# A change to a kernel

A Trainium2 kernel in Tile for eight cores. Each change is traced through the code before it is run; then its result is given, and at the end why.

## The inputs

From the reference program:

~~~python
kernel_name = 'mk_cond_seq_d1_seqx_r2_18eb6f'
_drawn_inputs = setup_float32
def setup_float32(seed: int=0):
    np.random.seed(seed)
    _w = jnp.asarray
    def _rec_inputs():
        import jax
        import jax.numpy as jnp
        _rk = jax.random.key(0)
        x = -0.0003929 + 0.9999 * jax.random.normal(jax.random.fold_in(_rk, 1), (8, 512, 512), jnp.float32)
        _lenS = 512 - jax.random.randint(jax.random.fold_in(_rk, 7), (8,), 0, max(1, 512 // 4) + 1, jnp.int32)
        _lenS2 = 512 - jax.random.randint(jax.random.fold_in(_rk, 8), (8,), 0, max(1, 512 // 4) + 1, jnp.int32)
        cond_256 = -0.0209273 + 1.04763 * jax.random.normal(jax.random.fold_in(_rk, 11), (8, 128), jnp.float32)
        return (x, cond_256)
    x, cond_256 = _rec_inputs()
    def _L0_cond_setup():
        import jax, jax.numpy as jnp
        import numpy as np
        EPS = 1e-06
        def act_quant(x):
            scale = 127.0 / jnp.clip(jnp.max(jnp.abs(x), axis=-1, keepdims=True), 1e-05, None)
            return jnp.clip(jnp.round(x * scale), -128.0, 127.0) / scale
        def weight_quant(w):
            scale = 1.0 / jnp.clip(jnp.mean(jnp.abs(w)), 1e-05, None)
            return jnp.clip(jnp.round(w * scale), -1.0, 1.0) / scale
        key = jax.random.key(0)
        k0, k1, k2, k3, k4 = jax.random.split(key, 5)
        B, S, D, FF, C = (4, 2048, 512, 2048, 128)
        return {'x': jax.random.normal(k0, (B, S, D), jnp.float32), 'cond': jax.random.normal(k1, (B, C), jnp.float32), 'norm_w': jax.random.normal(k2, (D, C), jnp.float32) * 0.02, 'up_w': jax.random.normal(k3, (2 * FF, D), jnp.float32) * 0.02, 'down_w': jax.random.normal(k4, (D, FF), jnp.float32) * 0.02}
    _L0_cond_all = _L0_cond_setup()
    _L0_cond_in = {k: v for k, v in _L0_cond_all.items() if k in ('norm_w', 'up_w', 'down_w')}
    del _L0_cond_all
    return {'x': x, 'cond_256': cond_256, 'L0_cond_norm_w': _L0_cond_in['norm_w'], 'L0_cond_up_w': _L0_cond_in['up_w'], 'L0_cond_down_w': _L0_cond_in['down_w']}
def setup_float32(seed=0):
    import zlib
    import numpy as np
    out = dict(_drawn_inputs(seed))
    spreads = {}
    factors = {}
    for name, (base, spread) in spreads.items():
        noise = np.random.default_rng([zlib.crc32(name.encode()), seed]).standard_normal(out[name].shape)
        drawn = base * np.exp(spread * noise) if base else spread * noise
        out[name] = jnp.asarray(drawn.astype(out[name].dtype))
    for name, factor in factors.items():
        out[name] = (out[name] * factor).astype(out[name].dtype)
    return out
def setup_inputs():
    return {k: jnp.asarray(v).astype(jnp.bfloat16) for k, v in setup_float32(0).items()}
~~~

## The kernel

This version passes the check below.

~~~python
from concourse import bass, mybir
from concourse.masks import make_identity
ACT = mybir.ActivationFunctionType
OP = mybir.AluOpType
AX = mybir.AxisListType
ENG = mybir.EngineType
BF16 = mybir.dt.bfloat16
FP16 = mybir.dt.float16
FP32 = mybir.dt.float32
I16 = mybir.dt.int16
ALL = ("core_a", "core_b", "hbm")
P = 128
NT = 4
KT = 4
MAGIC = 1536.0
def input_shard_spec():
    return {
        "x": (ALL, None, None),
        "cond_256": (ALL, None),
        "L0_cond_up_w": (ALL, None),
        "L0_cond_down_w": (None, ALL),
    }
def kernel(tc, ins, outs):
    nc = tc.nc
    x, cond = ins["x"], ins["cond_256"]
    nw, up, down = ins["L0_cond_norm_w"], ins["L0_cond_up_w"], ins["L0_cond_down_w"]
    out = outs[0]
    groups = [list(range(8))]
    engines = {ENG.PE, ENG.DVE, ENG.Activation, ENG.Pool, ENG.SP}
    with (
        tc.sbuf_pool(name="const", bufs=1) as cp,
        tc.sbuf_pool(name="work", bufs=3) as wp,
        tc.psum_pool(name="ps", bufs=2) as pp,
    ):
        up0a = cp.tile([P, 8, 2, 128], BF16, name="up0a")
        up0b = cp.tile([P, 8, 2, 128], BF16, name="up0b")
        upT = [None] + [cp.tile([P, 8, KT, 128], BF16, name=f"upT{i}") for i in range(1, 4)]
        dnT = cp.tile([P, 8, 2, 512], FP16, name="dnT")
        stat = cp.tile([P, 8], FP32, name="stat")
        pieces = [(0, 0, 512), (1, 0, 512), (2, 0, 512), (3, 0, 256), (3, 256, 256)]
        yg = [cp.tile([P, 8, w], BF16, name=f"yg{i}") for i, (_, _, w) in enumerate(pieces)]
        with (
            tc.collective(
                replica_groups=groups,
                shared_outs=[t[:] for t in (up0a, up0b, *upT[1:], dnT, stat, *yg)],
                sems=7 + len(pieces),
            ) as cc,
            tc.manual_schedule(engines=engines),
        ):
            s_up, s_up0b = cc.sems[0:4], cc.sems[4]
            s_stat, s_dn, s_y = cc.sems[5], cc.sems[6], cc.sems[7:]
            def bcast(dst, src, sem):
                inc = cc.remote_dma_broadcast_einops(
                    dst, src, remote_sem=sem, repeat="R p f -> S p R f"
                )
                trig = cc.last_trigger
                cc.wait_inc(sem, inc, acquire=[dst])
                return trig
            x_sb = cp.tile([P, NT, 512], BF16, name="x_sb")
            up_sb = cp.tile([P, 4, 512], BF16, name="up_sb")
            dn_sb = cp.tile([P, 4, 256], BF16, name="dn_sb")
            nw_sb = cp.tile([P, KT, 128], BF16, name="nw_sb")
            cond_sb = cp.tile([P, 128], BF16, name="cond_sb")
            upr = up[:, :].rearrange("(f p) d -> p f d", p=P)
            xr = x[0].rearrange("(g p) d -> p g d", p=P)
            nc.sync.dma_start(out=up_sb[:, 0:1], in_=upr[:, 0:1])
            nc.scalar.dma_start(out=x_sb[:, 0:1], in_=xr[:, 0:1])
            nc.sync.dma_start(out=cond_sb[:], in_=cond[0:1, :].to_broadcast([P, 128]))
            nc.scalar.dma_start(out=nw_sb[:], in_=nw[:, :].rearrange("(p k) c -> p k c", k=KT))
            nc.sync.dma_start(out=x_sb[:, 1:2], in_=xr[:, 1:2])
            nc.sync.dma_start(out=up_sb[:, 1:2], in_=upr[:, 1:2])
            nc.sync.dma_start(out=up_sb[:, 2:3], in_=upr[:, 2:3])
            warm = cp.tile([P, 512], BF16, name="warm")
            nc.vector.memset(warm[:], 0.5)
            ident = cp.tile([P, P], BF16, name="ident")
            make_identity(nc, ident[:])
            ident_h = cp.tile([P, P], FP16, name="ident_h")
            nc.vector.tensor_copy(ident_h[:], ident[:])
            ident_f = cp.tile([P, P], FP32, name="ident_f")
            nc.vector.tensor_copy(ident_f[:], ident[:])
            ones = cp.tile([P, P], FP32, name="ones")
            nc.vector.memset(ones[:], 1.0)
            def warmup(n):
                wt = pp.tile([P, 512], FP32, name="po")
                for i in range(n):
                    nc.tensor.matmul(wt[:], warm[:, 0:128], warm[:], start=True, stop=True)
            eps = cp.tile([P, 1], FP32, name="eps")
            nc.vector.memset(eps[:], 1e-6)
            pre = cp.tile([P, 1], FP32, name="pre")
            nc.scalar.activation(pre[:], eps[:], ACT.Sqrt)
            upk = up_sb[:].rearrange("p f (c k) -> p f k c", k=KT)
            mine = [cp.tile([P, KT, 128], BF16, name=f"mineU{f}") for f in range(4)]
            tps = [None] * 4
            def up_transpose(f):
                tps[f] = pp.tile([P, KT, 128], BF16, name="tp")
                for k in range(KT):
                    nc.tensor.transpose(tps[f][:, k], upk[:, f, k], ident[:])
            def up_send(f, eng, sem, k0=0, k1=KT, dst=None):
                op = nc.scalar.copy if eng is nc.scalar else nc.vector.tensor_copy
                ev = op(mine[f][:, k0:k1], tps[f][:, k0:k1])
                dst = upT[f] if dst is None else dst
                bcast(
                    dst[:].rearrange("p r k c -> p r (k c)"),
                    mine[f][:, k0:k1].rearrange("p k c -> p (k c)"),
                    sem,
                )
                return ev
            def after(dma, ev):
                tc.add_manual_dep(
                    dma.ins, ev.ins.name,
                    mybir.DependencyInfo(mybir.DependencyClass.Sync, mybir.DependencyReason.DATA),
                    reason="leave the DMA engines to the weight broadcasts",
                )
            ss = cp.tile([P, NT], FP32, name="ss")
            rstd = cp.tile([P, NT], FP32, name="rstd")
            cs = cp.tile([P, KT], FP32, name="cs")
            hT = cp.tile([P, KT, NT, 128], BF16, name="hT")
            def ssq(g):
                sq = wp.tile([P, 512], BF16, name="sq")
                nc.scalar.activation(sq[:], x_sb[:, g], ACT.Square, accum_out=ss[:, g:g + 1])
            neg_half = cp.tile([P, 2], FP32, name="neg_half")
            nc.vector.memset(neg_half[:], -0.5)
            rms = cp.tile([P, NT], FP32, name="rms")
            xns = [None] * NT
            def rstd_act(g):
                sl = slice(g, g + 1)
                nc.scalar.activation(rms[:, sl], ss[:, sl], ACT.Sqrt, bias=eps[:], scale=1.0 / 512)
                nc.vector.reciprocal(rstd[:, sl], rms[:, sl])
            def rstd_pool(sl):
                nc.vector.tensor_scalar(rms[:, sl], ss[:, sl], 1.0 / 512, 1e-6, OP.mult, OP.add)
                nc.gpsimd.tensor_tensor(rstd[:, sl], rms[:, sl], neg_half[:], OP.pow)
            def xnorm(g):
                xns[g] = wp.tile([P, 512], BF16, name="xn")
                nc.vector.tensor_scalar(xns[g][:], x_sb[:, g], rstd[:, g:g + 1], None, OP.mult)
            def col_scale(k):
                junk = wp.tile([P, 128], FP32, name="junk")
                nc.vector.tensor_tensor_reduce(
                    out=junk[:], in0=nw_sb[:, k], in1=cond_sb[:], op0=OP.mult, op1=OP.add,
                    scale=1.0, scalar=1.0, accum_out=cs[:, k:k + 1],
                )
            xts = [None] * NT
            def x_transpose(g):
                xts[g] = pp.tile([P, KT, 128], BF16, name="tp")
                xk = xns[g][:].rearrange("p (c k) -> p k c", k=KT)
                for k in range(KT):
                    nc.tensor.transpose(xts[g][:, k], xk[:, k], ident[:])
            def x_evac(g, k0=0, k1=KT):
                nc.vector.tensor_tensor(
                    hT[:, k0:k1, g], xts[g][:, k0:k1],
                    cs[:, k0:k1].unsqueeze(2).to_broadcast([P, k1 - k0, 128]), OP.mult
                )
            warmup(4)
            up_transpose(0)
            up_send(0, nc.vector, s_up[0], 0, 2, up0a)
            up_send(0, nc.vector, s_up0b, 2, 4, up0b)
            ssq(0)
            warmup(3)
            col_scale(0)
            col_scale(1)
            rstd_act(0)
            xnorm(0)
            col_scale(2)
            col_scale(3)
            x_transpose(0)
            x_evac(0, 0, 2)
            x_evac(0, 2, 4)
            ssq(1)
            rstd_act(1)
            xnorm(1)
            up_transpose(1)
            ev1 = up_send(1, nc.scalar, s_up[1])
            nc.scalar.activation(pre[:], eps[:], ACT.Gelu)
            after(nc.sync.dma_start(out=up_sb[:, 3:4], in_=upr[:, 3:4]), ev1)
            asum = cp.tile([P, 1], FP32, name="asum")
            junk2 = cp.tile([P, 1024], BF16, name="junk2")
            def dn_abs():
                nc.scalar.activation(
                    junk2[:], dn_sb[:].rearrange("p f c -> p (f c)"), ACT.Abs, accum_out=asum[:]
                )
                bcast(stat[:].rearrange("p (r f) -> p r f", f=1), asum[:], s_stat)
            mean = cp.tile([P, 1], FP32, name="mean")
            dq = cp.tile([P, 1024], FP16, name="dq")
            mineD = cp.tile([P, 2, 512], FP16, name="mineD")
            tot1 = cp.tile([P, 1], FP32, name="tot1")
            wsc = cp.tile([P, 1], FP32, name="wsc")
            pms = []
            def dn_total():
                nc.vector.tensor_reduce(out=tot1[:], in_=stat[:], axis=AX.X, op=OP.add)
            def dn_mean():
                pms.append(pp.tile([P, 1], FP32, name="tp"))
                nc.tensor.matmul(pms[0][:], ones[:], tot1[:], start=True, stop=True)
            def dn_quant():
                nc.vector.tensor_scalar(mean[:], pms[0][:], 1.0 / (512 * 2048), 1e-5, OP.mult, OP.max)
                nc.vector.reciprocal(wsc[:], mean[:])
                nc.vector.tensor_scalar(
                    dq[:], dn_sb[:].rearrange("p f c -> p (f c)"), wsc[:], MAGIC, OP.mult, OP.add
                )
                nc.vector.tensor_scalar(dq[:], dq[:], MAGIC + 1, MAGIC - 1, OP.min, OP.max)
            pts = [None] * 2
            def dn_transpose(f):
                pts[f] = pp.tile([P, KT, 128], FP16, name="tp")
                for d in range(4):
                    nc.tensor.transpose(
                        pts[f][:, d], dq[:, d * 256 + f * 128: d * 256 + f * 128 + 128], ident_h[:]
                    )
            def dn_evac(f):
                nc.vector.tensor_scalar(
                    mineD[:, f], pts[f][:].rearrange("p k c -> p (k c)"), -MAGIC, None, OP.add
                )
            def dn_send():
                bcast(
                    dnT[:].rearrange("p r f c -> p r (f c)"),
                    mineD[:].rearrange("p f c -> p (f c)"),
                    s_dn,
                )
            hbuf = [cp.tile([P, 16, 128], BF16, name=f"h{g}") for g in range(NT)]
            qbuf = [cp.tile([P, 16, 128], BF16, name=f"q{g}") for g in range(NT)]
            amax = [cp.tile([P, 512], BF16, name=f"amax{g}") for g in range(NT)]
            def wup(j, r, k):
                if j:
                    return upT[j][:, r, k]
                return up0a[:, r, k] if k < 2 else up0b[:, r, k - 2]
            def up_half(g, j, r0, t, k0=0, k1=KT):
                for r in range(4):
                    for k in range(k0, k1):
                        nc.tensor.matmul(
                            t[:, r], wup(j, r0 + r, k), hT[:, k, g],
                            start=(r == 0 and k == 0), stop=(r == 3 and k == KT - 1),
                        )
            def gated(g, j, gp, vp, mid=None):
                ge = wp.tile([P, 512], FP32, name="ge")
                nc.scalar.activation(ge[:], gp[:].rearrange("p r c -> p (r c)"), ACT.Gelu)
                if mid is not None:
                    mid()
                hq = hbuf[g][:].rearrange("p (r f) c -> p r f c", f=4)[:, :, j]
                nc.vector.tensor_tensor(
                    hq, vp[:], ge[:].rearrange("p (r c) -> p r c", r=4), OP.mult
                )
                am = amax[g]
                ab = am if j == 0 else wp.tile([P, 512], BF16, name="ab")
                nc.vector.tensor_scalar(
                    ab[:].rearrange("p (r c) -> p r c", r=4).bitcast(I16),
                    hq.bitcast(I16), 0x7FFF, None, OP.bitwise_and,
                )
                if j:
                    nc.vector.tensor_tensor(am[:], am[:], ab[:], OP.max)
            def up_tiles():
                return [pp.tile([P, 4, 128], FP32, name=n) for n in ("gp", "vp")]
            def seq(*fs):
                return lambda: [f() for f in fs]
            def up_quad(g, j, pe=None, mid=None):
                gp, vp = up_tiles()
                up_half(g, j, 4, gp)
                if pe is not None:
                    pe()
                up_half(g, j, 0, vp)
                gated(g, j, gp, vp, mid)
            def up_first():
                t0, t1 = up_tiles(), up_tiles()
                up_half(0, 0, 4, t0[0], 0, 2)
                up_half(0, 0, 0, t0[1], 0, 2)
                x_transpose(1)
                x_evac(1)
                up_half(0, 0, 4, t0[0], 2, 4)
                up_half(0, 0, 0, t0[1], 2, 4)
                gated(0, 0, *t0)
                up_transpose(2)
                ev2 = up_send(2, nc.scalar, s_up[2])
                after(nc.sync.dma_start(out=x_sb[:, 2:4], in_=xr[:, 2:4]), ev2)
                nc.sync.dma_start(out=dn_sb[:], in_=down[:, :].rearrange("(f p) d -> p f d", p=P))
                up_half(1, 0, 4, t1[0])
                up_half(1, 0, 0, t1[1])
                gated(1, 0, *t1)
            cdeq = [cp.tile([P, 1], FP32, name=f"cdeq{g}") for g in range(NT)]
            scol = [cp.tile([P, 1], FP32, name=f"scol{g}") for g in range(NT)]
            sbc = [cp.tile([P, 128], FP32, name=f"sbc{g}") for g in range(NT)]
            a1s = [cp.tile([P, 128], BF16, name=f"a1_{g}") for g in range(NT)]
            def fold(g):
                am = amax[g]
                nc.vector.tensor_tensor(am[:, 0:256], am[:, 0:256], am[:, 256:512], OP.max)
                nc.vector.tensor_tensor(a1s[g][:], am[:, 0:128], am[:, 128:256], OP.max)
            cts = [None] * NT
            def col_transpose(g):
                cts[g] = pp.tile([P, 128], BF16, name="tp")
                nc.tensor.transpose(cts[g][:], a1s[g][:], ident[:])
            def col(g):
                a2 = wp.tile([P, 1], FP32, name="a2")
                nc.vector.tensor_reduce(out=a2[:], in_=cts[g][:], axis=AX.X, op=OP.max)
                a3 = wp.tile([P, 1], FP32, name="a3")
                nc.vector.tensor_scalar(a3[:], a2[:], 1e-5, 1.0 / 127.0, OP.max, OP.mult)
                nc.vector.reciprocal(scol[g][:], a3[:])
                nc.vector.tensor_scalar(cdeq[g][:], a3[:], mean[:], None, OP.mult)
            def scale_bc(g):
                t = pp.tile([P, 128], FP32, name="tp")
                nc.tensor.transpose(t[:], scol[g][:].to_broadcast([P, 128]), ident_f[:])
                nc.scalar.copy(sbc[g][:], t[:])
            qis = {}
            def quant(g, j):
                qis[g, j] = wp.tile([P, 4, 128], I16, name="qi")
                nc.vector.tensor_tensor(
                    qis[g, j][:], hbuf[g][:, 4 * j:4 * j + 4],
                    sbc[g][:].unsqueeze(1).to_broadcast([P, 4, 128]), OP.mult,
                )
            def conv(g, j, eng=None):
                op = nc.vector.tensor_copy if eng is nc.vector else nc.scalar.copy
                op(qbuf[g][:, 4 * j:4 * j + 4], qis[g, j][:])
            pos = {}
            def down_mm(g, i0, i1, c0=0, w=512):
                if i0 == 0:
                    pos[g, c0] = pp.tile([P, 512], FP32, name="po")
                po = pos[g, c0]
                for i in range(i0, i1):
                    nc.tensor.matmul(
                        po[:, 0:w], qbuf[g][:, i], dnT[:, i // 2, i % 2, c0:c0 + w],
                        start=(i == 0), stop=(i == 15),
                    )
            def finish(n):
                g, c0, w = pieces[n]
                y = cp.tile([P, w], BF16, name=f"y{n}")
                nc.vector.scalar_tensor_tensor(
                    y[:], pos[g, c0][:, 0:w], cdeq[g][:], x_sb[:, g, c0:c0 + w], OP.mult, OP.add
                )
                bcast(yg[n][:], y[:], s_y[n])
                nc.sync.dma_start(
                    out=out[:, g * 128:(g + 1) * 128, c0:c0 + w].rearrange("r p d -> p r d"),
                    in_=yg[n][:],
                )
            up_first()
            up_quad(0, 1)
            up_quad(1, 1, pe=lambda: up_transpose(3))
            up_send(3, nc.scalar, s_up[3])
            up_quad(0, 2)
            ssq(2)
            ssq(3)
            rstd_pool(slice(2, 4))
            dn_abs()
            up_quad(1, 2)
            xnorm(2)
            xnorm(3)
            up_quad(0, 3, pe=lambda: x_transpose(2), mid=lambda: x_evac(2))
            dn_total()
            fold(0)
            dn_mean()
            dn_quant()
            up_quad(1, 3, pe=lambda: x_transpose(3), mid=lambda: x_evac(3))
            fold(1)
            dn_transpose(0)
            dn_evac(0)
            dn_transpose(1)
            dn_evac(1)
            dn_send()
            up_quad(2, 0, pe=seq(lambda: col_transpose(0), lambda: col_transpose(1)),
                    mid=seq(lambda: col(0), lambda: col(1)))
            up_quad(2, 1, pe=seq(lambda: scale_bc(0), lambda: scale_bc(1)))
            quant(0, 0)
            up_quad(2, 2)
            conv(0, 0)
            quant(0, 1)
            quant(0, 2)
            up_quad(2, 3)
            conv(0, 1)
            conv(0, 2)
            fold(2)
            quant(0, 3)
            up_quad(3, 0)
            conv(0, 3)
            quant(1, 0)
            down_mm(0, 0, 4)
            col_transpose(2)
            down_mm(0, 4, 12)
            conv(1, 0)
            col(2)
            quant(1, 1)
            conv(1, 1)
            scale_bc(2)
            down_mm(0, 12, 16)
            quant(1, 2)
            conv(1, 2)
            quant(1, 3)
            conv(1, 3)
            finish(0)
            up_quad(3, 1)
            quant(2, 0)
            conv(2, 0)
            quant(2, 1)
            conv(2, 1)
            down_mm(1, 0, 16)
            finish(1)
            up_quad(3, 2)
            quant(2, 2)
            up_quad(3, 3)
            conv(2, 2)
            fold(3)
            quant(2, 3)
            conv(2, 3)
            down_mm(2, 0, 6)
            col_transpose(3)
            col(3)
            down_mm(2, 6, 11)
            scale_bc(3)
            down_mm(2, 11, 16)
            quant(3, 0)
            conv(3, 0)
            quant(3, 1)
            conv(3, 1)
            finish(2)
            quant(3, 2)
            conv(3, 2)
            quant(3, 3)
            conv(3, 3, nc.vector)
            down_mm(3, 0, 16, 0, 256)
            finish(3)
            down_mm(3, 0, 16, 256, 256)
            finish(4)
~~~

## The check

Each version is built for the chip and then run in the instruction-level simulator with its race detector on. The run must end, and the outputs must be finite and agree with the reference within bounds. A version can fail by a data race, a semaphore race, a deadlock, NaN or inf, wrong values, a read of memory that it has not written, or a refusal by the build. The simulator fills memory that was never written with NaN and refuses most reads of bytes that still belong to an earlier tile. Tile gives a tile its slot at its first write; tiles of one tag take their slots in the order in which the code first writes them, while other ready work may be reordered; a deadlock over slots is found when the kernel is built.

## Change 1, to the kernel above

~~~diff
--- before.py
+++ after.py
@@ -1,4 +1,5 @@
 from concourse import bass, mybir
+from concourse.libnrt import ArmIdentity, get_dma_mask_from_physical
 from concourse.masks import make_identity
 ACT = mybir.ActivationFunctionType
 OP = mybir.AluOpType
@@ -13,6 +14,17 @@
 NT = 4
 KT = 4
 MAGIC = 1536.0
+ARMS = 512
+def chip_of(arm):
+    first = int(arm) - int(arm) % 8
+    return [ArmIdentity(first + i, n=ARMS) for i in range(8)]
+def root_of(arm):
+    (root,) = [core for core in chip_of(arm) if core.logical % 8 == 0]
+    return root
+def engine_mask(arm, root):
+    return get_dma_mask_from_physical(int(arm) % 128, int(root) % 128)
+def arrivals(root):
+    return sum(engine_mask(core, root).bit_count() for core in chip_of(root))
 def input_shard_spec():
     return {
         "x": (ALL, None, None),
@@ -314,17 +326,30 @@
                         po[:, 0:w], qbuf[g][:, i], dnT[:, i // 2, i % 2, c0:c0 + w],
                         start=(i == 0), stop=(i == 15),
                     )
+            ys = {}
             def finish(n):
                 g, c0, w = pieces[n]
                 y = cp.tile([P, w], BF16, name=f"y{n}")
                 nc.vector.scalar_tensor_tensor(
                     y[:], pos[g, c0][:, 0:w], cdeq[g][:], x_sb[:, g, c0:c0 + w], OP.mult, OP.add
                 )
-                bcast(yg[n][:], y[:], s_y[n])
-                nc.sync.dma_start(
-                    out=out[:, g * 128:(g + 1) * 128, c0:c0 + w].rearrange("r p d -> p r d"),
-                    in_=yg[n][:],
-                )
+                ys[n] = y
+            def collect():
+                for arm in tc.SwitchCoreId([ENG.Pool, ENG.SP], n=ARMS):
+                    rank = arm.logical % 8
+                    root = root_of(arm)
+                    for n, (g, c0, w) in enumerate(pieces):
+                        cc.remote_dma(
+                            yg[n][:, rank], ys[n][:], remote_sem=s_y[n],
+                            pid=root.pa.pnc, routing_id=root.pa.rid,
+                            dma_engine_mask=engine_mask(arm, root),
+                        )
+                        if rank == 0:
+                            cc.wait_inc(s_y[n], arrivals(root), acquire=[yg[n][:]])
+                            nc.sync.dma_start(
+                                out=out[:, g * 128:(g + 1) * 128, c0:c0 + w].rearrange("r p d -> p r d"),
+                                in_=yg[n][:],
+                            )
             up_first()
             up_quad(0, 1)
             up_quad(1, 1, pe=lambda: up_transpose(3))
@@ -412,3 +437,4 @@
             finish(3)
             down_mm(3, 0, 16, 256, 256)
             finish(4)
+            collect()
~~~

### Trace

1. Hunks in order.
 - Import hunk: brings in `ArmIdentity` and `get_dma_mask_from_physical`. No memory is touched.
 - Helper hunk: adds `ARMS = 512`, `chip_of`, `root_of`, `engine_mask` and `arrivals`. This is build-time arithmetic over core identities.
 - `finish` hunk: removes `bcast(yg[n]...)` and the SP `dma_start` to `out`, and stores `y` in `ys[n]`. It touches tiles `y0`..`y4`, `yg0`..`yg4`, semaphores `s_y[0..4]` and the output tensor.
 - `collect` (same hunk): a switch over core identity on Pool and SP, with one `remote_dma` per piece. The wait and the store stand under `if rank == 0`.
 - Last hunk: one call of `collect()` after `finish(4)`.

2. Helper arithmetic. For arm 0, `first = 0 - 0 % 8 = 0`, so the chip is identities 0..7. For arm 13, `first = 8`, giving 8..15. For arm 511, `first = 504`, giving 504..511. `(root,) = [...]` demands exactly one member with `logical % 8 == 0`. If logical numbering permutes cores only inside a chip, each block of eight holds one such member. The body of `ArmIdentity` is not printed, so that mapping is not shown. If it failed, the unpacking would raise at build. `int(root) % 128` reduces 504 to 120, which fits a node of 16 chips with 8 cores each.

3. Shapes of the sends. `yg[n]` is `[P, 8, w]`, so `yg[n][:, rank]` is `[128, w]`, and `ys[n][:]` is `[128, w]`. For n=0, w=512. For n=3 and n=4, w=256. All are BF16. For rank 0 the column is 0, for rank 4 it is 4, for rank 7 it is 7, so the eight senders write disjoint slices of the root's buffer. Partitions sit in dim 0 on both sides, as the Trainium skill's SBUF page requires of an SBUF access. The shapes agree.

4. Do the sends have their data? `ys[n]` is written by `scalar_tensor_tensor` on the vector engine in `finish(n)`. All five finishes precede `collect()` in code: `finish(0)` early, then 1, 2, 3, 4. Tags `y{n}` are distinct in a `bufs=1` pool, so no `y` tile is evicted before its send. The send reads `ys[n][:]` as a named tile, which gives Tile a dependency on the vector write. The first trip (n=0), a middle trip (n=2) and the last (n=4) each have a writer under the same key. No unwritten read appears in the sends.

5. Could `ys` delay the release of PSUM? `pos[g, c0]` is still read inside `finish`, in the place where it was read before. The order of first writes of tag `po` stays: the warm-ups, then `(0,0)`, `(1,0)`, `(2,0)`, `(3,0)`, `(3,256)`. With two slots, `(3,256)` needs the slot of `(2,0)`, whose last reader is `finish(2)`, already earlier. The PSUM cycle is not altered.

6. Semaphore counts. The old code took `inc` from the broadcast and waited for it on every core. Now the root waits for `arrivals(root)`, the sum over the eight cores of the bit count of each mask. With one mark per participating DMA engine, a wait for the full sum fits the Trainium skill's DMA page, which has each engine post its own strongly ordered increment after its data. Each piece has its own `s_y[n]`, used once, so no later send can fill an earlier piece's count. What increment `cc.remote_dma` really posts is not printed. On the seven other ranks no send increments `s_y`, since `pid` and `routing_id` name the root, and no `cc.wait_inc` stands in their arms. The removed broadcasts thus take their waits with them. From the printed arithmetic neither an early pass nor an endless wait follows.

7. Is there a cycle between cores? The root's SP waits for senders whose Pool sends depend on their own vector results. Those results depend on `s_up`, `s_up0b`, `s_stat` and `s_dn`, all unchanged broadcasts that precede `collect`. Pool order in the root arm is send 0, send 1 and so on, and no send depends on a store. Whether the wait sits on SP or on Pool, seven senders never wait for the root's wait or store within this block, so the other cores' counts arrive in any case. If the wait for n=0 sat on Pool behind send 0, the root's own share would already be issued. No hang follows.

8. Could the send into the root's `yg` meet another access? The old stores of `yg` are gone, and the only reader is the root's SP store after `wait_inc(... acquire=[yg[n][:]])`. Columns are disjoint by rank. No crossbar transpose is used, so the skill's hang condition for transposes beside remote writes is absent. Closed by the acquire line.

9. Who writes `out`? The old line stood in `finish` without a condition, so all eight cores stored `out[:, g*128:(g+1)*128, c0:c0+w]` for all eight batches. Now the store stands under `if rank == 0`. Root, n=0: rows 0..127, columns 0..511, all eight `r`. Root, n=2: rows 256..383. Root, n=3 and n=4: rows 384..511, columns 0..255 and 256..511. The root's `out` is complete.

10. The same walk on rank 4: `ys[0]` to `ys[4]` go to the root, `rank == 0` is false, and the arm ends. No other line of the kernel writes `outs[0]`. Ranks 1 through 7 therefore end with an `out` to which nothing was written. Is `out` a buffer shared by the eight cores? `input_shard_spec` splits only inputs and no output sharding is declared. The original made each core receive all eight `y` pieces and store the full tensor, which fits a replicated output with a copy per core. A shared tensor would have had eight unordered stores to the same bytes in the passing version, and no race was reported there. The copies are therefore separate.

11. Consequence: seven copies hold memory that was never written, which the simulator fills with NaN. Whether the check reads every core's copy or only the first is not printed. If it reads only the first, the root's copy is complete and correct by steps 3 to 9. If it reads all, NaN appears in the outputs.

12. Size of the switch: 512 arms with five sends each make 2560 sends on Pool, plus 320 stores in 64 root arms. Only one arm runs. The Trainium skill does not say a limit on program length here, and no SBUF tile is added.

13. Weighing. The sends, counts and slots hold up in the printed lines. The largest exposure is the store behind `if rank == 0`, which leaves ranks 1 to 7 without any output. It is certain on every schedule, and whether it is seen depends on which copies are compared. Build checks on the switch or on the identities come second. The forecast is NaN in the outputs of the non-root cores, with a pass remaining quite possible if only the root's copy counts.

Verdict before the run: it produces NaN or inf (chance of passing: 46 in 100).

### Result

The version passed the check.

## Why change 1 passed

A near version read memory that it had not written, or went out of bounds:

~~~text
concourse.bass_interp.WorkerFailure: Worker process crashed during simulation: 3 (exit code 1), 4 (exit code 1), 5 (exit code 1), 6 (exit code 1), 7 (exit code 1), 8 (exit code 1)
Worker 3 raised RuntimeError: Attempt to read data for sbuf tensor yg0_110 (id: 13) accessed memory that's uninitialized
(The other workers' errors are in this exception's `raised`, and on stderr.)
~~~

From that version to this one:

~~~diff
--- before.py
+++ after.py
@@ -336,8 +336,8 @@
                 ys[n] = y
             def collect():
-                for arm in tc.SwitchCoreId([ENG.Pool], n=ARMS):
+                for arm in tc.SwitchCoreId([ENG.Pool, ENG.SP], n=ARMS):
                     rank = arm.logical % 8
                     root = root_of(arm)
-                    for n in range(len(pieces)):
+                    for n, (g, c0, w) in enumerate(pieces):
                         cc.remote_dma(
                             yg[n][:, rank], ys[n][:], remote_sem=s_y[n],
@@ -347,9 +347,8 @@
                         if rank == 0:
                             cc.wait_inc(s_y[n], arrivals(root), acquire=[yg[n][:]])
-                for n, (g, c0, w) in enumerate(pieces):
-                    nc.sync.dma_start(
-                        out=out[:, g * 128:(g + 1) * 128, c0:c0 + w].rearrange("r p d -> p r d"),
-                        in_=yg[n][:],
-                    )
+                            nc.sync.dma_start(
+                                out=out[:, g * 128:(g + 1) * 128, c0:c0 + w].rearrange("r p d -> p r d"),
+                                in_=yg[n][:],
+                            )
             up_first()
             up_quad(0, 1)
~~~

The easiest place to break is the read of `yg[n]`. Every core has that buffer, but `pid=root.pa.pnc` and `routing_id=root.pa.rid` steer all eight slices `yg[n][:, rank]` to the root, so on the other seven nothing fills it.

The line that protects it is `if rank == 0:`, with the `nc.sync.dma_start` that reads `yg[n][:]` inside it. The settled rule is that `cc.wait_inc` only declares a count, and later reads of the acquired buffer on this core wait for it. The root's store is such a read, in the same arm, so it waits for `arrivals(root)`. Putting `ENG.SP` in the switch lets that store stand in the arm.

The near version stored after the switch, on every core. A read after the join can be made to wait for a count, but no count puts data in a non-root `yg`. Worker 3 raised "accessed memory that's uninitialized" on `yg0_110`, the first piece's buffer. Six workers crashed; worker 3's text is the one shown, and the same cause for the other five is likely. Why the list does not name all seven non-root cores is not printed.

That the unwritten `out` of ranks 1 to 7 does not fail the check is known from this result alone. Which copies are compared, or whether `out` is shared, is not printed. A run on a chip: not run.

The trace in hindsight. Step 10 claimed more than the printed lines allow: "The copies are therefore separate." The result does not settle whether they are. The step inferred this from the absence of a reported race in the passing kernel and of an output sharding. Step 11 then admitted that the compared copies are "not printed", yet step 13 still put NaN first, and that forecast is what the result refutes. What was assumed without checking is that an `out` left unwritten on a core counts as a failed output. The printed code does not show how `outs[0]` is compared, but it did show that the root's store covers all eight batches and all five `pieces`, as step 9 found, so a complete output exists on rank 0.

Step 7 also left open "Whether the wait sits on SP or on Pool". By the settled rule `wait_inc` itself sits on neither: it executes nothing by default, and what waits is the root's read of `yg[n]`, the store issued from SP. Its conclusion of no hang stands. The slot order in step 5 and the counts in step 12 (2560 sends, 64 root arms, 320 stores) recount correctly.

To carry over. When a broadcast becomes a gather to one core, check that every read of the gathered buffer, the final store included, sits in the arm of the core that receives it. A forecast that a missing store on other cores fails needs evidence that their outputs are compared.
